# A change to a kernel

A Trainium2 kernel in raw Bass. Each change is traced through the code before it is run; then its result is given, and at the end why.

## The inputs

The reference program's inputs, by name, type and shape:

~~~text
x: float32 [16, 64, 512]
ctx_1024: float32 [16, 1601, 512]
mask_1x1xSxS2_ik0: int32 [1, 1, 64, 1601]
L0_xattn_w_q: float32 [512, 512]
L0_xattn_w_k: float32 [512, 512]
L0_xattn_w_v: float32 [512, 512]
L0_xattn_w_o: float32 [512, 512]
L0_attn_w_qkv: float32 [512, 1536]
L0_attn_b_qkv: float32 [1536]
L0_attn_a_q: float32 [32, 16]
L0_attn_b_q: float32 [16, 32]
L0_attn_a_v: float32 [32, 16]
L0_attn_b_v: float32 [16, 32]
L0_attn_w_proj: float32 [512, 512]
L0_attn_b_proj: float32 [512]
L0_ffn_wg1: float32 [512, 128]
L0_ffn_bg1: float32 [128]
L0_ffn_wg2: float32 [128, 40]
L0_ffn_bg2: float32 [40]
L0_ffn_We: float32 [20, 512, 512]
L0_ffn_be: float32 [20, 512]
~~~

## The kernel

This version passes the check below. Parts that the changes do not touch are left out, as marked.

~~~python
import concourse.bass as bass
from concourse import mybir
from contextlib import ExitStack
class Queue:
    def __init__(self, name):
        self.name = name
        self.items = []
        self.sem = None
        self.count = 0
        self.seen = {}
    def use(self, sem):
        self.sem, self.count, self.seen = sem, 0, {}
    def wait(self, *tokens):
        for t in tokens:
            if t is None:
                continue
            sem, value = t
            if self.seen.get(id(sem), 0) < value:
                self.seen[id(sem)] = value
                self.items.append(("wait", sem, value))
        return self
    def op(self, fn, inc=True):
        if inc:
            self.count += 1
            self.items.append(("op", fn, self.sem))
            return (self.sem, self.count)
        self.items.append(("op", fn, None))
        return None
    def alone(self, fn):
        if self.count:
            self.wait((self.sem, self.count))
        return self.op(fn)
    def dma(self, fn, sem, at):
        at[sem[1]] = at.get(sem[1], 0) + 16
        self.items.append(("dma", fn, sem[0]))
        return (sem[0], at[sem[1]])
    def run(self, eng):
        scopes = []
        for it in self.items:
# ... lines 40 to 55 left out
def perceiver(nc, t, out):
    f32, f32r, i32, u32 = mybir.dt.float32, mybir.dt.float32r, mybir.dt.int32, mybir.dt.uint32
    ALU, ACT, AX = mybir.AluOpType, mybir.ActivationFunctionType, mybir.AxisListType
    NB, H, D, T, CW, SW, NC_, E = 16, 16, 512, 1024, 404, 101, 4, 20
    EPS = 1e-5
    SCALE = 32.0 ** -0.5
    root = ExitStack()
    pe, act, dve, pool, sp = Queue("pe"), Queue("act"), Queue("dve"), Queue("pool"), Queue("sp")
    engines = (pe, act, dve, pool, sp)
    at = {}
    with root:
        def sem(name):
            return root.enter_context(nc.semaphore(name))
        def sb(name, shape, dt=f32, es=root):
            return es.enter_context(nc.sbuf_tensor(name, shape, dt))
        def dsem(name):
            return (sem(name), name)
        pb = [root.enter_context(nc.psum_tensor(f"bank{i}", [128, 512], f32)) for i in range(8)]
        def new_sems(tag):
            for q in engines:
                q.use(sem(f"s_{q.name}{tag}"))
        def load(dst, src, s, after=()):
            sp.wait(*after)
            return sp.dma(lambda e: e.dma_start(dst, src), s, at)
        cst = sb("cst", [128, 384])
        x_sb = sb("x_sb", [128, 8, D])
# ... lines 82 to 84 left out
        ident = cst[:, 0:128]
        iota20 = cst[:, 160:180]
        new_sems("0")
        d_c = dsem("d_c")
        t_cst = load(cst[:, :], t["cst"], d_c)
        def mm3(o, lhs, rhs, start, stop, last=None):
            lh, ll = lhs
            rh, rl = rhs
            pe.op(lambda e: e.matmul(o, lh, rh, start=start, stop=False), inc=False)
            pe.op(lambda e: e.matmul(o, lh, rl, start=False, stop=False), inc=False)
            return pe.op(lambda e: e.matmul(o, ll, rh, start=False, stop=stop), inc=stop)
        def split_rest(dst_lo, src, hi):
            return dve.op(lambda e: e.tensor_tensor(dst_lo, src, hi.bitcast(f32), ALU.subtract))
        def split(raw, hi, lo, t_raw, hi_on=act):
            hi_on.wait(*t_raw)
            if hi_on is act:
                th = act.op(lambda e: e.activation(hi, raw, ACT.Copy))
            else:
                th = hi_on.alone(lambda e: e.tensor_copy(hi, raw))
            dve.wait(th, *t_raw)
            return th, split_rest(lo, raw, hi)
        def layernorm(i, dst, t_x, free, extra=None):
            dve.wait(*t_x)
            a = dve.op(lambda e: e.bn_stats(stats[:, i, :], x_sb[:, i, :]))
            dve.wait(a)
            a = dve.op(lambda e: e.bn_aggr(mv[:, i, :], stats[:, i, :]))
            dve.wait(a)
            a = dve.op(lambda e: e.tensor_scalar(rstd[:, i:i + 1], mv[:, i, 1:2], EPS, None, ALU.add))
            pool.wait(a, t_cst)
            a = pool.alone(lambda e: e.tensor_tensor(rstd[:, i:i + 1], rstd[:, i:i + 1], cst[:, 140:141], ALU.pow))
            if extra is not None:
                dve.wait(a, extra[1])
                a = dve.op(lambda e: e.tensor_tensor(rstd[:, i:i + 1], rstd[:, i:i + 1], extra[0], ALU.mult))
            dve.wait(a, *free)
            return dve.op(lambda e: e.tensor_scalar(dst, x_sb[:, i, :], mv[:, i, 0:1], rstd[:, i:i + 1],
                                                    ALU.subtract, ALU.mult))
        def transposed(i, src, t_src, bank, free, hi, lo):
            pe.wait(*t_src, *free)
            for k in range(4):
                tt = pe.op(lambda e, k=k: e.transpose(bank[:, k * 128:(k + 1) * 128],
                                                      src[:, k * 128:(k + 1) * 128], ident), inc=(k == 3))
            dh = hi[:, :, i * 128:(i + 1) * 128]
            dl = lo[:, :, i * 128:(i + 1) * 128]
            pv = bank[:, :].rearrange("p (k n) -> p k n", k=4)
            act.wait(tt)
            th = act.op(lambda e: e.activation(dh, pv, ACT.Copy))
            dve.wait(th, tt)
            tl = split_rest(dl, pv, dh)
            return th, tl
        acc = sb("acc", [128, NB, 8, 32])
# ... lines 135 to 156 left out
        xt = [sb(f"xt{j}", [128, 4, T], f32r, first) for j in range(2)]
        xn = sb("xn", [128, 2, D], f32, first)
# ... lines 159 to 163 left out
        t_x = [load(x_sb[:, 4 * h:4 * h + 4, :], xv[4 * h:4 * h + 4].rearrange("i p d -> p i d"), d_x[h])
               for h in range(2)]
# ... lines 166 to 198 left out
        regs = {}
        def read_count(q):
            q.wait(t_ids)
            q.items.append(("do", lambda e: regs.__setitem__(q.name, e.value_load(ids[0:1, 4:5], min_val=1,
                                                                                  max_val=4))))
        def read_chunk(j):
            sp.wait(t_ids)
            sp.items.append(("do", lambda e: regs.__setitem__("chunk", e.value_load(ids[0:1, j:j + 1], min_val=0,
                                                                                    max_val=3))))
# ... lines 208 to 213 left out
        t_xt = []
# ... lines 215 to 224 left out
        for hf in range(2):
            for m in range(4):
                bank = pb[n % 3]
                pe.wait(*t_wqs, *t_xt[4 * hf + 3], free_b[n % 3])
                for k in range(4):
                    tt = mm3(bank[:, :], [w[:, k, m * 128:(m + 1) * 128] for w in wq],
# ... lines 231 to 255 left out
        def prepare_ctx(n, b):
            s = n % 2
            sp.wait(*(st["craw"][s] or ()))
            tl = sp.dma(lambda e: e.dma_start(craw[:, s], t["ctx"][b, bass.ds(regs["chunk"], 1)].rearrange(
                "a p k n -> (a p) k n")), d_ctx[s], at)
            pool.wait(tl, st["cfree"][s])
            th = pool.alone(lambda e: e.tensor_copy(chi[:, s], craw[:, s]))
            dve.wait(th, tl, st["cfree"][s])
            tlo = split_rest(clo[:, s], craw[:, s], chi[:, s])
            st["craw"][s] = (th, tlo)
            st["t_split"][n] = (th, tlo)
            pool.wait(t_q, st["qfree"][s], *t_z)
            tq = []
            for r in range(4):
# ... lines 270 to 273 left out
            for th_, dl, src, dh in tq:
                pool.wait(th_)
                tt_ = pool.alone(lambda e, dl=dl, src=src, dh=dh: e.tensor_tensor(dl, src, dh.bitcast(f32),
                                                                               ALU.subtract))
            st["qd"][n] = tt_
        def take_bank():
            i = st["kvn"] % 3
            st["kvn"] += 1
            return i, st["kv"][i]
        def k_part(n, g):
            i, free = take_bank()
            s = n % 2
            pe.wait(*t_wks, *st["t_split"][n], free)
            for k in range(4):
                tt = mm3(pb[i][:, 0:CW], [w[:, k, g * 128:(g + 1) * 128] for w in wk],
                         [chi[:, s, k, :], clo[:, s, k, :]], k == 0, k == 3)
            act.wait(tt, st["K"][g])
            th = act.op(lambda e: e.activation(kk[0][:, g, :], pb[i][:, 0:CW], ACT.Copy))
            dve.wait(tt, th, st["K"][g])
            tl = split_rest(kk[1][:, g, :], pb[i][:, 0:CW], kk[0][:, g, :])
            st["kv"][i] = tl
            return th, tl
        def v_part(n, i4):
            i, free = take_bank()
            s = n % 2
            pe.wait(*t_wvs, free)
            for k in range(4):
                tt = mm3(pb[i][0:SW, :], [c[:, s, k, i4 * SW:(i4 + 1) * SW] for c in (chi, clo)],
                         [w[:, k, :] for w in wv], k == 0, k == 3)
            act.wait(tt, st["V"])
            st["kv"][i] = tv = act.op(lambda e: e.activation(vv[:, i4, :], pb[i][0:SW, :], ACT.Copy))
            st["cfree"][s] = tt
            return tv
# ... lines 307 to 343 left out
                st["T"][u] = te = dve.op(lambda e: e.tensor_copy(dst, bank[0:SW, :]))
            return te
        def pv_part(n, b, p8, te, t_v):
            slot = p8 % 4
            pe.wait(te, *t_v)
            if p8 == 0:
                pe.wait(st["O"])
            for i4 in range(4):
                tt = pe.op(lambda e, i4=i4: e.matmul(pb[7][:, p8 * 64:(p8 + 1) * 64], pt[:, slot, i4, :],
                                                     vv[:, i4, p8 * 64:(p8 + 1) * 64], start=(i4 == 0),
                                                     stop=(i4 == 3)), inc=(i4 == 3))
            st["PT"][slot] = tt
            st["V"] = tt
            return tt
# ... lines 358 to 383 left out
        def segment(seg):
            read_chunk(seg)
            sp.wait(st["capread"], st["cap"])
            if seg == 0:
                sp.wait(t_pe0, t_q, *t_wvs)
            for src, dst in ((t["mask"], mski), (t["excl"], None)):
                if dst is not None:
# ... lines 391 to 441 left out
        for q in engines:
            q.items.append(("do", lambda e: e.drain().then_inc(s_bar, 1)))
        new_sems("1")
        for q in engines:
            q.items.append(("wait", s_bar, 5))
        second.close()
        lasting.close()
        xt = [sb(f"xu{j}", [128, 4, T], f32r) for j in range(2)]
        xn = sb("xm", [128, 2, D])
        raw = sb("raw", [128, 2, 4, D])
        wh = [sb(f"wh{j}", [128, 2, 4, D], f32r) for j in range(2)]
# ... lines 453 to 457 left out
        ws = {"n": 0, "rawfree": [None, None], "whfree": [None, None]}
        def fetch(src):
            n = ws["n"]
            ws["n"] += 1
            s = n % 2
            return s, load(raw[:, s], src, d_raw[s], after=ws["rawfree"][s] or ())
        def weight(src):
            s, tl = fetch(src)
            act.wait(ws["whfree"][s])
            dve.wait(ws["whfree"][s])
            tt = split(raw[:, s], wh[0][:, s], wh[1][:, s], [tl])
            ws["rawfree"][s] = tt
            return s, tt
        bank = {"n": 0, "free": [None] * 3}
        def take(banks=(0, 1, 2)):
            i = bank["n"] % 3
            bank["n"] += 1
            return i, bank["free"][i]
        def heads_to_features(i, t_acc, bias, free):
            bk = pb[5 + i % 2]
            pe.wait(*t_acc, free[i % 2])
            for j in range(4):
                b2, g2 = divmod(j, 2)
                tt = pe.op(lambda e, j=j, b2=b2, g2=g2: e.transpose(
                    bk[:, j * 128:(j + 1) * 128],
                    acc[:, 2 * i + b2, 4 * g2:4 * g2 + 4, :].rearrange("p a c -> p (a c)"), ident), inc=(j == 3))
            src = bk[:, :].rearrange("p (b c q) -> p c b q", b=2, c=4)
            dst = [x[:, :, i * 128:(i + 1) * 128].rearrange("p c (b q) -> p c b q", b=2) for x in xt]
            act.wait(tt)
            if bias is None:
                th = act.op(lambda e: e.activation(dst[0], src, ACT.Copy))
                dve.wait(th, tt)
                tl = split_rest(dst[1], src, dst[0])
            else:
                act.wait(bias[1])
                for c in range(4):
                    th = act.op(lambda e, c=c: e.activation(dst[0][:, c], src[:, c], ACT.Identity,
                                                            bias=bias[0][:, c:c + 1]))
                dve.wait(th, tt, bias[1])
                for c in range(4):
                    tl = dve.op(lambda e, c=c: e.scalar_tensor_tensor(
                        out=dst[1][:, c], in0=src[:, c], scalar=bias[0][:, c:c + 1], in1=dst[0][:, c].bitcast(f32),
                        op0=ALU.add, op1=ALU.subtract))
            free[i % 2] = tl
            return th, tl
        def project(i, s, t_w, t_in, then):
            b_, free = take()
            pe.wait(*t_w, *t_in, free)
            for k in range(4):
                tt = mm3(pb[b_][:, :], [v[:, k, i * 128:(i + 1) * 128] for v in xt], [w[:, s, k, :] for w in wh],
                         k == 0, k == 3)
            bank["free"][b_] = r = then(pb[b_], tt)
            return r
        def feature_major(m, hf, s, t_w, t_in, then):
            b_, free = take()
            pe.wait(*t_w, *t_in, free)
            for k in range(4):
                tt = mm3(pb[b_][:, :], [w[:, s, k, m * 128:(m + 1) * 128] for w in wh],
                         [v[:, k, hf * 512:(hf + 1) * 512] for v in xt], k == 0, k == 3)
            ws["whfree"][s] = tt
            bank["free"][b_] = r = then(pb[b_], tt)
            return r
        def residual(i, bias):
            def then(bk, tt):
                dve.wait(tt)
                r = dve.op(lambda e: e.tensor_tensor(x_sb[:, i, :], x_sb[:, i, :], bk[:, :], ALU.add))
                if bias:
                    dve.wait(r, t_bro)
                    r = dve.op(lambda e: e.tensor_tensor(x_sb[:, i, :], x_sb[:, i, :], bproj, ALU.add))
                return r
            return then
        def norm_all(t_x):
            out_, fx, fb = [], [None, None], [None, None]
            for i in range(8):
                tn = layernorm(i, xn[:, i % 2, :], [t_x[i]], [fx[i % 2]])
                th, tl = transposed(i, xn[:, i % 2, :], [tn], pb[5 + i % 2], [fb[i % 2]], xt[0], xt[1])
                fx[i % 2], fb[i % 2] = th, tl
                out_.append((th, tl))
            return out_
        s_wo, t_wo = weight(t["wo"])
        a = dve.op(lambda e: e.reciprocal(ls[:, :, :], ls[:, :, :]))
        free = [None, None]
        t_x1 = []
        for i in range(8):
            dve.wait(a)
            ta = dve.op(lambda e, i=i: e.tensor_tensor(
                acc[:, 2 * i:2 * i + 2, :, :], acc[:, 2 * i:2 * i + 2, :, :],
                ls[:, 2 * i:2 * i + 2, :].unsqueeze(3).to_broadcast([128, 2, 8, 32]), ALU.mult))
            ti = heads_to_features(i, [ta], None, free)
            t_x1.append(project(i, s_wo, t_wo, ti, residual(i, False)))
        ws["whfree"][s_wo] = (pe.sem, pe.count)
        mid = ExitStack()
        lora = sb("lora", [16, 4, 128], f32, mid)
        mbd = sb("mbd", [128, 2, 128], f32, mid)
        bl = sb("bl", [128, 8], f32, mid)
        qT = sb("qT", [128, 4, T], f32, mid)
        kT = sb("kT", [128, 4, T], f32, mid)
        v2 = sb("v2", [128, 8, D], f32, mid)
        qd = sb("qd", [128, 2, 2, 4, 128], f32, mid)
        p2 = sb("p2", [128, 2, 8, 2, 64], f32, mid)
        pt2 = sb("pt2", [128, 8, 128], f32, mid)
        mx2 = sb("mx2", [128, 2, 16], f32, mid)
        ls2 = sb("ls2", [128, 2, 16], f32, mid)
        t_lo = load(lora[:, :, :], t["lora"], d_b)
        t_z = pool.alone(lambda e: e.memset(qd[:, :, :, :, :], 0.0))
        pe.wait(t_lo)
        for j in range(2):
            tt = pe.op(lambda e, j=j: e.matmul(pb[7][:, j * 128:(j + 1) * 128], lora[:, 2 * j, :],
                                               lora[:, 2 * j + 1, :], start=True, stop=True))
        for j in range(2):
            dve.wait(tt, t_cst)
            a = dve.op(lambda e, j=j: e.tensor_tensor(mbd[:, j, :], pb[7][:, j * 128:(j + 1) * 128], cst[:, 256:384],
                                                      ALU.mult))
            dve.wait(a)
            t_mbd = dve.op(lambda e, j=j: e.tensor_tensor(mbd[:, j, :], mbd[:, j, :], ident, ALU.add))
        pe.wait(t_mbd, t_bro)
        for c in range(4):
            pe.op(lambda e, c=c: e.matmul(pb[7][:, 256 + c:257 + c], mbd[:, 0, :], bcol[:, c:c + 1], start=True,
                                          stop=True), inc=False)
            tt = pe.op(lambda e, c=c: e.matmul(pb[7][:, 260 + c:261 + c], mbd[:, 1, :], bcol[:, 8 + c:9 + c],
                                               start=True, stop=True), inc=(c == 3))
        dve.wait(tt)
        t_bl = dve.op(lambda e: e.tensor_copy(bl[:, :], pb[7][:, 256:264]))
        t_xt = norm_all(t_x1)
        def weight_lora(src, j):
            s, tl = fetch(src)
            for k in range(4):
                b_, free_ = take()
                pe.wait(tl, t_mbd, free_)
                for g in range(4):
                    tt_ = pe.op(lambda e, g=g, k=k, b_=b_: e.matmul(
                        pb[b_][:, g * 128:(g + 1) * 128], raw[:, s, g, k * 128:(k + 1) * 128], mbd[:, j, :],
                        start=True, stop=True), inc=(g == 3))
                act.wait(tt_, ws["whfree"][s])
                th = act.op(lambda e, k=k, b_=b_: e.activation(wh[0][:, s, k, :], pb[b_][:, :], ACT.Copy))
                dve.wait(th, tt_, ws["whfree"][s])
                bank["free"][b_] = tlo = split_rest(wh[1][:, s, k, :], pb[b_][:, :], wh[0][:, s, k, :])
            ws["rawfree"][s] = (tt_,)
            return s, (th, tlo)
        def biased(dst, col, t_col):
            def then(bk, tt):
                act.wait(tt, t_col)
                return act.op(lambda e: e.activation(dst, bk[:, :], ACT.Identity, bias=col))
            return then
        def copied(dst):
            def then(bk, tt):
                act.wait(tt)
                return act.op(lambda e: e.activation(dst, bk[:, :], ACT.Copy))
            return then
        s_, tw = weight_lora(t["w2q"], 0)
# ... lines 608 to 611 left out
        s_, tw = weight(t["w2k"])
# ... lines 613 to 616 left out
        s_, tw = weight_lora(t["w2v"], 1)
        for i in range(8):
            t_v2 = project(i, s_, tw, (), copied(v2[:, i, :]))
        ws["whfree"][s_] = t_lastv = (pe.sem, pe.count)
# ... lines 621 to 623 left out
        t_x2 = []
        for i in range(8):
            s = i % 2
            pool.wait(t_qT, fr2["qd"][s], t_z)
            for b2 in range(2):
                for r in range(4):
# ... lines 630 to 658 left out
            a = dve.op(lambda e, s=s: e.tensor_reduce(ls2[:, s, :], p2[:, s].rearrange("p t b k -> p (t b) k"),
                                                      AX.X, ALU.add))
            dve.wait(a)
            t_rl = dve.op(lambda e, s=s: e.reciprocal(ls2[:, s, :], ls2[:, s, :]))
            ev = []
            for h in range(2):
                pe.wait(te, fr2["T"][h])
                for j in range(4):
                    tt = pe.op(lambda e, h=h, j=j, s=s: e.transpose(
                        pb[5 + h][:, j * 128:(j + 1) * 128],
                        p2[:, s, 4 * h + j].rearrange("p b k -> p (b k)"), ident), inc=(j == 3))
                dst = pt2[:, 4 * h:4 * h + 4, :].rearrange("p a c -> p (a c)")
                if h:
                    act.wait(tt, fr2["pt2"])
                    w_ = act.op(lambda e, dst=dst, h=h: e.activation(dst, pb[5 + h][:, :], ACT.Copy))
                else:
                    dve.wait(tt, fr2["pt2"])
                    w_ = dve.op(lambda e, dst=dst, h=h: e.tensor_copy(dst, pb[5 + h][:, :]))
                fr2["T"][h] = w_
                ev.append(w_)
            fr2["p2"][s] = tt
            t_acc = []
            for b2 in range(2):
                bk = pb[(7, 2)[b2]]
                pe.wait(*ev, t_v2, t_bl, fr2["O"][b2], bank["free"][2])
                for p8 in range(8):
                    r = slice(64 * b2, 64 * b2 + 64)
                    tt = pe.op(lambda e, p8=p8, r=r, bk=bk, i=i: e.matmul(
                        bk[:, p8 * 64:(p8 + 1) * 64], pt2[r, p8, :], v2[r, i, p8 * 64:(p8 + 1) * 64],
                        start=True, stop=True), inc=(p8 == 7))
                fr2["pt2"] = tt
                ov = bk[:, :].rearrange("p (t c) -> p t c", t=8)
                lv = ls2[:, s, :].rearrange("p (t b) -> p t b", b=2)
                dve.wait(tt, t_rl)
                for h in range(2):
                    r = slice(64 * h, 64 * h + 64)
                    w_ = dve.op(lambda e, r=r, h=h, b2=b2, i=i, ov=ov, lv=lv: e.tensor_tensor(
                        acc[r, 2 * i + b2, :, :], ov[r, :, 32 * h:32 * h + 32],
                        lv[r, :, b2:b2 + 1].to_broadcast([64, 8, 32]), ALU.mult))
                fr2["O"][b2] = w_
                t_acc.append(w_)
            pe.wait(t_lastv)
            fr2["T"] = list(fr2["T"])
            ti = heads_to_features(i, t_acc + [fr2["T"][i % 2]], (bl[:, 4:8], t_bl), fr2["h"])
            fr2["T"][i % 2] = ti[1]
            b_ = i % 2
            pe.wait(*t_wp, *ti, bank["free"][b_])
            for k in range(4):
                tt = mm3(pb[b_][:, :], [v[:, k, i * 128:(i + 1) * 128] for v in xt],
                         [w[:, s_wp, k, :] for w in wh], k == 0, k == 3)
            bank["free"][b_] = tr = residual(i, True)(pb[b_], tt)
            t_x2.append(tr)
        ws["whfree"][s_wp] = tt
        bank["free"][2] = fr2["O"][1]
        mid.close()
        g1raw = sb("g1raw", [128, 4, 128])
        g1 = [sb(f"g1{j}", [128, 4, 128], f32r) for j in range(2)]
        gw = sb("gw", [128, 24])
        be = sb("be", [E, D])
        hT = sb("hT", [128, T])
        pr = sb("pr", [128, 8, E])
        gt = sb("gt", [128, 8, E])
        mg = sb("mg", [128, 8, 8])
        mi = sb("mi", [128, 8, 8], u32)
        mf = sb("mf", [128, 8, 8])
        sg = sb("sg", [128, 8])
        gT = sb("gT", [E, T])
        dve.wait(t_x2[7])
        d_g = [dsem(f"d_g{i}") for i in range(3)]
        t_g1 = load(g1raw[:, :, :], t["wg1"], d_g[0], after=[t_x2[7]])
        t_gw = load(gw[:, :], t["wg2"], d_g[1])
        t_be = load(be[:, :], t["be"], d_g[2])
        act.wait(t_x2[7])
        t_g1s = split(g1raw[:, :, :], g1[0][:, :, :], g1[1][:, :, :], [t_g1])
        t_xt = norm_all(t_x2)
        for hf in range(2):
            b_, fr_ = take()
            pe.wait(*t_g1s, *t_xt[4 * hf + 3], fr_)
            for k in range(4):
                tt = mm3(pb[b_][:, :], [w[:, k, :] for w in g1], [v[:, k, hf * 512:(hf + 1) * 512] for v in xt],
                         k == 0, k == 3)
            act.wait(tt, t_gw)
            bank["free"][b_] = t_h = act.op(lambda e, b_=b_, hf=hf: e.activation(
                hT[:, hf * 512:(hf + 1) * 512], pb[b_][:, :], ACT.Gelu, bias=gw[:, 20:21]))
        pe.wait(t_h, t_gw)
        for i in range(8):
            tt = pe.op(lambda e, i=i: e.matmul(pb[7][:, i * E:(i + 1) * E], hT[:, i * 128:(i + 1) * 128],
                                               gw[:, 0:20], start=True, stop=True), inc=(i == 7))
        dve.wait(tt, t_bro)
        lg = pb[7][:, 0:8 * E].rearrange("p (i e) -> p i e", e=E)
        a = dve.op(lambda e: e.tensor_tensor(pr[:, :, :], lg, bg2.unsqueeze(1).to_broadcast([128, 8, E]), ALU.add))
        dve.wait(a)
        a = dve.op(lambda e: e.tensor_reduce(sg[:, :], pr[:, :, :], AX.X, ALU.max))
        dve.wait(a)
        a = dve.op(lambda e: e.tensor_tensor(pr[:, :, :], pr[:, :, :],
                                             sg[:, :].unsqueeze(2).to_broadcast([128, 8, E]), ALU.subtract))
        act.wait(a)
        a = act.op(lambda e: e.activation(pr[:, :, :], pr[:, :, :], ACT.Exp))
        dve.wait(a)
        a = dve.op(lambda e: e.tensor_reduce(sg[:, :], pr[:, :, :], AX.X, ALU.add))
        dve.wait(a)
        a = dve.op(lambda e: e.reciprocal(sg[:, :], sg[:, :]))
        dve.wait(a)
        a = dve.op(lambda e: e.tensor_tensor(pr[:, :, :], pr[:, :, :],
                                             sg[:, :].unsqueeze(2).to_broadcast([128, 8, E]), ALU.mult))
        dve.wait(a)
        for i in range(8):
            a = dve.op(lambda e, i=i: e.max(out=mg[:, i, :], in_=pr[:, i, :]))
        dve.wait(a)
        for i in range(8):
            a = dve.op(lambda e, i=i: e.max_index(mi[:, i, :], mg[:, i, :], pr[:, i, :]))
        dve.wait(a)
        a = dve.op(lambda e: e.tensor_copy(mf[:, :, :], mi[:, :, :]))
        dve.wait(a)
        for i in range(8):
            a = dve.op(lambda e, i=i: e.tensor_scalar(gt[:, i, :], iota20, mf[:, i, 0:1], None, ALU.is_equal))
        dve.wait(a)
        for i in range(8):
            a = dve.op(lambda e, i=i: e.scalar_tensor_tensor(out=gt[:, i, :], in0=iota20, scalar=mf[:, i, 1:2],
                                                             in1=gt[:, i, :], op0=ALU.is_equal, op1=ALU.add))
        dve.wait(a)
        t_gt = dve.op(lambda e: e.tensor_tensor(gt[:, :, :], gt[:, :, :], pr[:, :, :], ALU.mult))
        pe.wait(t_gt)
        for hf in range(2):
            for j in range(4):
                i = 4 * hf + j
                tt = pe.op(lambda e, i=i, j=j, hf=hf: e.transpose(pb[5 + hf][0:E, j * 128:(j + 1) * 128],
                                                                  gt[:, i, :], ident), inc=(j == 3))
            dve.wait(tt)
            t_gT = dve.op(lambda e, hf=hf: e.tensor_copy(gT[:, hf * 512:(hf + 1) * 512], pb[5 + hf][0:E, :]))
        t_y = []
        for i in range(8):
            b_, fr_ = take()
            pe.wait(t_gT, t_be, fr_)
            tt = pe.op(lambda e, i=i, b_=b_: e.matmul(pb[b_][:, :], gT[:, i * 128:(i + 1) * 128], be[:, :],
                                                      start=True, stop=True))
            bank["free"][b_] = r_ = residual(i, False)(pb[b_], tt)
            t_y.append(r_)
        def gated(i, x_):
            def then(bk, tt):
                dve.wait(tt, t_y[i])
                t_y[i] = dve.op(lambda e: e.scalar_tensor_tensor(
                    out=x_sb[:, i, :], in0=bk[:, :], scalar=gt[:, i, x_:x_ + 1], in1=x_sb[:, i, :], op0=ALU.mult,
                    op1=ALU.add))
                return t_y[i]
            return then
        d_out = dsem("d_out")
        nxt = weight(t["We"][0])
        for x_ in range(E):
            s_, tw = nxt
            if x_ + 1 < E:
                nxt = weight(t["We"][x_ + 1])
            for i in range(8):
                r_ = project(i, s_, tw, (), gated(i, x_))
                if x_ == E - 1:
                    sp.wait(r_)
                    t_o = sp.dma(lambda e, i=i: e.dma_start(out.rearrange("(i b) q d -> i (b q) d", b=2)[i],
                                                            x_sb[:, i, :]), d_out, at)
            ws["whfree"][s_] = (pe.sem, pe.count)
        sp.wait(t_o)
        block = root.enter_context(nc.Block())
        @block.sync
        def _(eng):
            sp.run(eng)
        @block.gpsimd
        def _(eng):
            pool.run(eng)
        @block.scalar
        def _(eng):
            act.run(eng)
        @block.vector
        def _(eng):
            dve.run(eng)
        @block.tensor
        def _(eng):
            pe.run(eng)
def kernel(**inputs):
    import numpy as _np
    import concourse.bacc as _bacc
    from concourse import mybir as _mybir
    from concourse.bass_utils import run_bass_kernel_spmd as _run
    v = {k: _np.asarray(a) for k, a in inputs.items()}
    NC, CW, K = 4, 404, 1601
    lead = NC * CW - K
    def kmajor(w):
        return w.reshape(4, 128, -1).transpose(1, 0, 2)
    ctx = _np.concatenate([_np.zeros((16, lead, 512), _np.float32), v["ctx_1024"]], 1)
    mask = _np.concatenate([_np.zeros((64, lead), _np.int32), v["mask_1x1xSxS2_ik0"][0, 0]], 1)
    excl = _np.zeros((NC, 128, CW), _np.float32)
    excl[0, :, :lead] = -3e38
    cst = _np.zeros((128, 384), _np.float32)
    cst[:, 0:128] = _np.eye(128)
    cst[0:4, 128:132] = _np.eye(4)
    cst[0:4, 132:136] = _np.triu(_np.ones((4, 4)))
    cst[0, 136:140] = _np.arange(4)
    cst[:, 140] = -0.5
    cst[:, 160:180] = _np.arange(20)
    cst[:, 256:384] = 2.0 * _np.kron(_np.eye(4), _np.ones((32, 32)))
    def heads(w):
        return w.reshape(2, 4, 2, 32, -1).transpose(1, 3, 0, 2, 4).reshape(128, 4, -1)
    wqkv, bqkv = v["L0_attn_w_qkv"], v["L0_attn_b_qkv"]
    bro = _np.zeros((128, 568), _np.float32)
    bro[:, 0:512] = v["L0_attn_b_proj"]
    bro[:, 512:516] = bqkv[0:512].reshape(4, 128).T
    bro[:, 516:520] = bqkv[512:1024].reshape(4, 128).T
    bro[:, 520:524] = heads(bqkv[1024:1536])[:, :, 0]
    bro[:, 528:548] = v["L0_ffn_bg2"][:20]
    wg2 = _np.zeros((128, 24), _np.float32)
    wg2[:, 0:20] = v["L0_ffn_wg2"][:, :20]
    wg2[:, 20] = v["L0_ffn_bg1"]
    lora = _np.stack([_np.tile(v["L0_attn_a_q"].T, (1, 4)), _np.tile(v["L0_attn_b_q"], (1, 4)),
                      _np.tile(v["L0_attn_a_v"].T, (1, 4)), _np.tile(v["L0_attn_b_v"], (1, 4))], 1)
    arrays = {
        "x": v["x"],
        "ctx": ctx.reshape(16, NC, CW, 4, 128).transpose(0, 1, 4, 3, 2),
        "mask": mask.reshape(64, NC, CW).transpose(1, 0, 2),
        "excl": excl,
        "cst": cst,
        "bro": bro,
        "wq": kmajor(v["L0_xattn_w_q"].T),
        "wk": kmajor(v["L0_xattn_w_k"].T),
        "wv": kmajor(v["L0_xattn_w_v"].T),
        "wo": heads(v["L0_xattn_w_o"].T),
        "w2q": kmajor(wqkv[:, 0:512].T),
        "w2k": kmajor(wqkv[:, 512:1024]),
        "w2v": kmajor(wqkv[:, 1024:1536].T),
        "wproj": heads(v["L0_attn_w_proj"]),
        "lora": lora,
        "wg1": kmajor(v["L0_ffn_wg1"]),
        "wg2": wg2,
        "be": v["L0_ffn_be"],
        "We": v["L0_ffn_We"].reshape(20, 4, 128, 512).transpose(0, 2, 1, 3),
    }
    nc = _bacc.Bacc("TRN2", target_bir_lowering=False, num_devices=1)
    fed, t = {}, {}
    for name, a in arrays.items():
        a = _np.ascontiguousarray(a)
        fed[f"in_{name}"] = a
        t[name] = nc.dram_tensor(f"in_{name}", a.shape, _mybir.dt.from_np(a.dtype), kind="ExternalInput").ap()
    out = nc.dram_tensor("out_0_dram", (16, 64, 512), _mybir.dt.float32, kind="ExternalOutput").ap()
    perceiver(nc, t, out)
    r = _run(nc, [fed], core_ids=[0])
    return r.results[0]["out_0_dram"]
~~~

## The check

Each version is built for the chip and then run in the instruction-level simulator with its race detector on. The run must end, and the outputs must be finite and agree with the reference within bounds. A version can fail by a data race, a semaphore race, a deadlock, NaN or inf, wrong values, a read of memory that it has not written, or a refusal by the build. The simulator fills memory that was never written with NaN and refuses most reads of bytes that still belong to an earlier tile.

## Change 1, to the kernel above

~~~diff
--- before.py
+++ after.py
@@ -526,14 +526,27 @@
                     r = dve.op(lambda e: e.tensor_tensor(x_sb[:, i, :], x_sb[:, i, :], bproj, ALU.add))
                 return r
             return then
-        def norm_all(t_x):
+        def norm_all(t_x, keep=None):
             out_, fx, fb = [], [None, None], [None, None]
             for i in range(8):
-                tn = layernorm(i, xn[:, i % 2, :], [t_x[i]], [fx[i % 2]])
-                th, tl = transposed(i, xn[:, i % 2, :], [tn], pb[5 + i % 2], [fb[i % 2]], xt[0], xt[1])
+                dst = xn[:, i % 2, :] if keep is None else keep[:, i, :]
+                tn = layernorm(i, dst, [t_x[i]], [fx[i % 2]])
+                th, tl = transposed(i, dst, [tn], pb[5 + i % 2], [fb[i % 2]], xt[0], xt[1])
                 fx[i % 2], fb[i % 2] = th, tl
                 out_.append((th, tl))
             return out_
+        zero = sb("zero", [128, D])
+        d_z = dsem("d_z")
+        t_zero = pool.alone(lambda e: e.memset(zero[:, :], 0.0))
+        sp.wait(t_zero)
+        for j in range(5):
+            t_xg0 = sp.dma(lambda e, j=j: e.dma_start(
+                t["xg"][7 * j * 128:7 * (j + 1) * 128, :].rearrange("(a p) n -> p a n", p=128),
+                zero[:, :].unsqueeze(1).to_broadcast([128, 7, D])), d_z, at)
+        for j in range(3):
+            t_xg0 = sp.dma(lambda e, j=j: e.dma_start(
+                t["yg"][(E + 5 * j) * 128:(E + 5 * j + 5) * 128, :].rearrange("(a p) n -> p a n", p=128),
+                zero[:, :].unsqueeze(1).to_broadcast([128, 5, D])), d_z, at)
         s_wo, t_wo = weight(t["wo"])
         a = dve.op(lambda e: e.reciprocal(ls[:, :, :], ls[:, :, :]))
         free = [None, None]
@@ -723,14 +736,36 @@
         mf = sb("mf", [128, 8, 8])
         sg = sb("sg", [128, 8])
         gT = sb("gT", [E, T])
+        m1 = sb("m1", [128, 8, E])
+        m2 = sb("m2", [128, 8, E])
+        sel = sb("sel", [128, 8, E])
+        pre = sb("pre", [128, 9, E])
+        sl = sb("sl", [128, 8, E])
+        sm2 = sb("sm2", [128, 8, E])
+        sf = sb("sf", [128, 2, 8])
+        si = sb("si", [128, 2, 8], u32)
+        sm = sb("sm", [E, 10])
+        orep = sb("orep", [E, 128])
+        ob = sb("ob", [128, 60])
+        jc = sb("jc", [1, 15, E])
+        jf = sb("jf", [1, 16])
+        ji = sb("ji", [1, 16], i32)
+        cs2 = sb("cs2", [128, 660])
+        wr = sb("wr", [128, 5, 4, D])
+        xi = sb("xi", [128, 3, D])
+        xo = [sb(f"xo{j}", [128, 2, 4, 128], f32r) for j in range(2)]
+        yo = xn
+        yga = wr[:, 0:2].rearrange("p r (a c) n -> p (r a) c n", c=2)
         dve.wait(t_x2[7])
         d_g = [dsem(f"d_g{i}") for i in range(3)]
         t_g1 = load(g1raw[:, :, :], t["wg1"], d_g[0], after=[t_x2[7]])
         t_gw = load(gw[:, :], t["wg2"], d_g[1])
         t_be = load(be[:, :], t["be"], d_g[2])
+        t_cs2 = load(cs2[:, :], t["cs2"], dsem("d_cs2"))
         act.wait(t_x2[7])
         t_g1s = split(g1raw[:, :, :], g1[0][:, :, :], g1[1][:, :, :], [t_g1])
-        t_xt = norm_all(t_x2)
+        xall = acc[:, :, :, :].rearrange("p b t c -> p (b t c)").rearrange("p (i n) -> p i n", i=8)
+        t_xt = norm_all(t_x2, xall)
         for hf in range(2):
             b_, fr_ = take()
             pe.wait(*t_g1s, *t_xt[4 * hf + 3], fr_)
@@ -771,13 +806,72 @@
         a = dve.op(lambda e: e.tensor_copy(mf[:, :, :], mi[:, :, :]))
         dve.wait(a)
         for i in range(8):
-            a = dve.op(lambda e, i=i: e.tensor_scalar(gt[:, i, :], iota20, mf[:, i, 0:1], None, ALU.is_equal))
-        dve.wait(a)
+            a = dve.op(lambda e, i=i: e.tensor_scalar(m1[:, i, :], iota20, mf[:, i, 0:1], None, ALU.is_equal))
+            a = dve.op(lambda e, i=i: e.tensor_scalar(m2[:, i, :], iota20, mf[:, i, 1:2], None, ALU.is_equal))
+        dve.wait(a)
+        t_sel = dve.op(lambda e: e.tensor_tensor(sel[:, :, :], m1[:, :, :], m2[:, :, :], ALU.add))
+        dve.wait(t_sel)
+        a = t_sel
+        dve.op(lambda e: e.memset(pre[:, 0, :], 0.0))
+        a = dve.op(lambda e: e.tensor_copy(pre[:, 1, :], sel[:, 0, :]))
+        for i in range(1, 8):
+            dve.wait(a)
+            a = dve.op(lambda e, i=i: e.tensor_tensor(pre[:, i + 1, :], pre[:, i, :], sel[:, i, :], ALU.add))
+        t_gt = dve.op(lambda e: e.tensor_tensor(gt[:, :, :], sel[:, :, :], pr[:, :, :], ALU.mult))
+        upper, ones = cs2[:, 0:128], cs2[:, 128:256]
+        tri, ks, e128, esh, jg = cs2[0:E, 256:296], cs2[0:E, 300:307], cs2[:, 320:340], cs2[:, 340:360], \
+            cs2[0:1, 360:660]
+        pe.wait(a, t_sel, t_cs2)
+        pe.op(lambda e: e.matmul(pb[7][:, 0:160], upper, sel[:, :, :].rearrange("p i e -> p (i e)"), start=True,
+                                 stop=False), inc=False)
+        pe.op(lambda e: e.matmul(pb[7][:, 0:160], ones, pre[:, 0:8, :].rearrange("p i e -> p (i e)"), start=False,
+                                 stop=True), inc=False)
+        t_pos = pe.op(lambda e: e.matmul(pb[3][0:E, 0:1], pre[:, 8, :], ones[:, 0:1], start=True, stop=True))
+        dve.wait(t_pos, t_cs2)
+        a = dve.op(lambda e: e.tensor_copy(sm[0:E, 8:9], pb[3][0:E, 0:1]))
+        dve.wait(a)
+        a = dve.op(lambda e: e.tensor_scalar(sm[0:E, 0:7], ks, sm[0:E, 8:9], None, ALU.is_lt))
+        dve.wait(a)
+        a = dve.op(lambda e: e.tensor_reduce(sm[0:E, 9:10], sm[0:E, 0:7], AX.X, ALU.add))
+        dve.wait(a)
+        a = dve.op(lambda e: e.tensor_scalar(orep[:, :], ones[0:E, :], sm[0:E, 9:10], None, ALU.mult))
+        pe.wait(a)
+        a = pe.op(lambda e: e.matmul(pb[4][:, 0:40], orep[:, :], tri, start=True, stop=True))
+        dve.wait(a)
+        a = dve.op(lambda e: e.tensor_copy(ob[:, 0:40], pb[4][:, 0:40]))
+        dve.wait(a)
+        a = dve.op(lambda e: e.scalar_tensor_tensor(out=ob[:, 40:60], in0=ob[:, 0:20], scalar=128.0, in1=esh,
+                                                    op0=ALU.mult, op1=ALU.add))
+        b0 = dve.op(lambda e: e.tensor_tensor(jc[:, :, :], ob[0:1, 20:40].unsqueeze(1).to_broadcast([1, 15, E]),
+                                              jg.rearrange("p (j e) -> p j e", e=E), ALU.is_le))
+        dve.wait(a, b0)
+        posv = pb[7][:, 0:160].rearrange("p (i e) -> p i e", e=E)
+        a = dve.op(lambda e: e.tensor_scalar(sl[:, :, :], posv, 128.0, None, ALU.is_ge))
+        b0 = dve.op(lambda e: e.tensor_reduce(jf[:, 0:15], jc[:, :, :], AX.X, ALU.add))
+        dve.wait(a)
+        a = dve.op(lambda e: e.tensor_tensor(sl[:, :, :], sl[:, :, :],
+                                             ob[:, 40:60].unsqueeze(1).to_broadcast([128, 8, E]), ALU.mult))
+        dve.wait(a, b0)
+        a = dve.op(lambda e: e.tensor_tensor(sl[:, :, :], sl[:, :, :], posv, ALU.add))
+        b0 = dve.op(lambda e: e.tensor_scalar(ji[:, 0:15], jf[:, 0:15], float(E - 1), None, ALU.min))
+        t_ji = dve.op(lambda e: e.tensor_copy(ji[:, 15:16], ob[0:1, 39:40]))
+        dve.wait(a)
+        a = dve.op(lambda e: e.tensor_tensor(sl[:, :, :], sl[:, :, :],
+                                             e128.unsqueeze(1).to_broadcast([128, 8, E]), ALU.add))
+        dve.wait(a)
+        for m_, col in ((m1, 0), (m2, 1)):
+            a = dve.op(lambda e, m_=m_: e.tensor_tensor(sm2[:, :, :], m_[:, :, :], sl[:, :, :], ALU.mult))
+            dve.wait(a)
+            a = dve.op(lambda e, col=col: e.tensor_reduce(sf[:, col, :], sm2[:, :, :], AX.X, ALU.add))
+            dve.wait(a)
+        t_slot = dve.op(lambda e: e.tensor_copy(si[:, :, :], sf[:, :, :]))
+        d_sc, d_ga = dsem("d_sc"), dsem("d_ga")
+        pool.wait(t_slot, t_xg0, t_xt[7][0])
         for i in range(8):
-            a = dve.op(lambda e, i=i: e.scalar_tensor_tensor(out=gt[:, i, :], in0=iota20, scalar=mf[:, i, 1:2],
-                                                             in1=gt[:, i, :], op0=ALU.is_equal, op1=ALU.add))
-        dve.wait(a)
-        t_gt = dve.op(lambda e: e.tensor_tensor(gt[:, :, :], gt[:, :, :], pr[:, :, :], ALU.mult))
+            for c in range(2):
+                t_sc = pool.dma(lambda e, i=i, c=c: e.indirect_dma_start(
+                    out=t["xg"][:, :], out_offset=bass.IndirectOffsetOnAxis(ap=si[:, c, i:i + 1], axis=0),
+                    in_=xall[:, i, :], in_offset=None), d_sc, at)
         pe.wait(t_gt)
         for hf in range(2):
             for j in range(4):
@@ -794,27 +888,109 @@
                                                       start=True, stop=True))
             bank["free"][b_] = r_ = residual(i, False)(pb[b_], tt)
             t_y.append(r_)
-        def gated(i, x_):
-            def then(bk, tt):
-                dve.wait(tt, t_y[i])
-                t_y[i] = dve.op(lambda e: e.scalar_tensor_tensor(
-                    out=x_sb[:, i, :], in0=bk[:, :], scalar=gt[:, i, x_:x_ + 1], in1=x_sb[:, i, :], op0=ALU.mult,
-                    op1=ALU.add))
-                return t_y[i]
-            return then
+        R = 5
+        d_we = [dsem(f"d_we{i}") for i in range(R)]
+        d_xi = [dsem(f"d_xi{i}") for i in range(3)]
+        d_yo = [dsem(f"d_yo{i}") for i in range(2)]
+        fe = {"raw": [None] * R, "xi": [None] * 3, "xo": [None, None], "yo": [None] * 2, "T": [t_gT, t_gT],
+              "wh": [ws["whfree"][0], ws["whfree"][1]], "y": [None, None]}
+        ybank = [pb[3], pb[4]]
+        fe["y"] = [t_slot, t_slot]
+        def expert_weight(n, src, free=()):
+            r = n % R
+            sp.wait(*(fe["raw"][r] or ()), *free)
+            return sp.dma(lambda e: e.dma_start(wr[:, r], src(e)), d_we[r], at)
+        def expert_tokens(n):
+            r = n % 3
+            sp.wait(t_sc, fe["xi"][r])
+            return sp.dma(lambda e: e.dma_start(xi[:, r, :], t["xg"][n * 128:(n + 1) * 128, :]), d_xi[r], at)
+        def prepare(n, tw_, tx_):
+            s_, r, h = n % 2, n % R, n % 2
+            act.wait(tw_, fe["wh"][s_])
+            th = act.op(lambda e: e.activation(wh[0][:, s_], wr[:, r], ACT.Copy))
+            dve.wait(th, tw_, fe["wh"][s_])
+            tl = split_rest(wh[1][:, s_], wr[:, r], wh[0][:, s_])
+            fe["raw"][r] = (th, tl)
+            bk = pb[5 + h]
+            pe.wait(tx_, fe["T"][h])
+            for k in range(4):
+                tt = pe.op(lambda e, k=k: e.transpose(bk[:, k * 128:(k + 1) * 128],
+                                                      xi[:, n % 3, k * 128:(k + 1) * 128], ident), inc=(k == 3))
+            fe["xi"][n % 3] = tt
+            pv = bk[:, :].rearrange("p (k n) -> p k n", k=4)
+            act.wait(tt, fe["xo"][h])
+            xh = act.op(lambda e: e.activation(xo[0][:, h], pv, ACT.Copy))
+            dve.wait(xh, tt, fe["xo"][h])
+            fe["T"][h] = xl = split_rest(xo[1][:, h], pv, xo[0][:, h])
+            return th, tl, xh, xl
+        def block_of(n, ready):
+            s_ = n % 2
+            pe.wait(*ready, fe["y"][s_])
+            for k in range(4):
+                tt = mm3(ybank[s_][:, :], [v[:, s_, k, :] for v in xo], [w[:, s_, k, :] for w in wh], k == 0, k == 3)
+            fe["wh"][s_] = fe["xo"][s_] = tt
+            act.wait(tt, fe["yo"][n % 2])
+            fe["y"][s_] = ty = act.op(lambda e: e.activation(yo[:, n % 2, :], ybank[s_][:, :], ACT.Copy))
+            sp.wait(ty)
+            fe["yo"][n % 2] = sp.dma(lambda e: e.dma_start(t["yg"][n * 128:(n + 1) * 128, :], yo[:, n % 2, :]),
+                                     d_yo[n % 2], at)
+        we_tok = {n: expert_weight(n, lambda e, n=n: t["We"][n], free=[t_x2[7]]) for n in range(R)}
+        xi_tok = {n: expert_tokens(n) for n in range(2)}
+        ready = prepare(0, we_tok[0], xi_tok[0])
+        for n in range(E):
+            if n + 2 < E:
+                xi_tok[n + 2] = expert_tokens(n + 2)
+            nxt = prepare(n + 1, we_tok[n + 1], xi_tok[n + 1]) if n + 1 < E else None
+            if n + R < E:
+                we_tok[n + R] = expert_weight(n + R, lambda e, n=n: t["We"][n + R])
+            block_of(n, ready)
+            ready = nxt
+        for q in engines:
+            q.wait(t_ji)
+            q.items.append(("do", lambda e, q=q: regs.__setitem__(q.name, e.value_load(
+                ji[0:1, 15:16], min_val=0, max_val=15))))
+        for j in range(15):
+            n = E + j
+            for q in engines:
+                q.items.append(("if", lambda e, q=q, j=j: regs[q.name] > j))
+            sp.items.append(("do", lambda e, j=j: regs.__setitem__("x", e.value_load(
+                ji[0:1, j:j + 1], min_val=0, max_val=E - 1))))
+            tw_ = expert_weight(n, lambda e: t["We"][bass.ds(regs["x"], 1)].rearrange("a p k n -> (a p) k n"))
+            tx_ = expert_tokens(n)
+            block_of(n, prepare(n, tw_, tx_))
+            sp.wait(fe["yo"][n % 2])
+        for j in range(15):
+            for q in engines:
+                q.items.append(("endif",))
+        s_bar2 = sem("s_bar2")
+        for d in d_yo:
+            sp.items.append(("wait", d[0], 8 * E))
+        for q in engines:
+            q.items.append(("do", lambda e: e.drain().then_inc(s_bar2, 1)))
+        new_sems("2")
+        for q in engines:
+            q.items.append(("wait", s_bar2, 5))
+        d_ga = [dsem(f"d_ga{i}") for i in range(4)]
         d_out = dsem("d_out")
-        nxt = weight(t["We"][0])
-        for x_ in range(E):
-            s_, tw = nxt
-            if x_ + 1 < E:
-                nxt = weight(t["We"][x_ + 1])
-            for i in range(8):
-                r_ = project(i, s_, tw, (), gated(i, x_))
-                if x_ == E - 1:
-                    sp.wait(r_)
-                    t_o = sp.dma(lambda e, i=i: e.dma_start(out.rearrange("(i b) q d -> i (b q) d", b=2)[i],
-                                                            x_sb[:, i, :]), d_out, at)
-            ws["whfree"][s_] = (pe.sem, pe.count)
+        gf = [None] * 4
+        for i in range(8):
+            r = i % 4
+            pool.wait(gf[r])
+            for c in range(2):
+                tg = pool.dma(lambda e, i=i, c=c, r=r: e.indirect_dma_start(
+                    out=yga[:, r, c, :], out_offset=None, in_=t["yg"][:, :],
+                    in_offset=bass.IndirectOffsetOnAxis(ap=si[:, c, i:i + 1], axis=0)), d_ga[r], at)
+            dve.wait(tg)
+            a = dve.op(lambda e, i=i, r=r: e.scalar_tensor_tensor(
+                out=x_sb[:, i, :], in0=yga[:, r, 0, :], scalar=mg[:, i, 0:1], in1=x_sb[:, i, :], op0=ALU.mult,
+                op1=ALU.add))
+            dve.wait(a)
+            gf[r] = a = dve.op(lambda e, i=i, r=r: e.scalar_tensor_tensor(
+                out=x_sb[:, i, :], in0=yga[:, r, 1, :], scalar=mg[:, i, 1:2], in1=x_sb[:, i, :], op0=ALU.mult,
+                op1=ALU.add))
+            sp.wait(a)
+            t_o = sp.dma(lambda e, i=i: e.dma_start(out.rearrange("(i b) q d -> i (b q) d", b=2)[i],
+                                                    x_sb[:, i, :]), d_out, at)
         sp.wait(t_o)
         block = root.enter_context(nc.Block())
         @block.sync
@@ -854,6 +1030,15 @@
     cst[:, 140] = -0.5
     cst[:, 160:180] = _np.arange(20)
     cst[:, 256:384] = 2.0 * _np.kron(_np.eye(4), _np.ones((32, 32)))
+    cs2 = _np.zeros((128, 660), _np.float32)
+    cs2[:, 0:128] = _np.triu(_np.ones((128, 128)), 1)
+    cs2[:, 128:256] = 1.0
+    cs2[0:20, 256:276] = _np.triu(_np.ones((20, 20)), 1)
+    cs2[0:20, 276:296] = _np.triu(_np.ones((20, 20)))
+    cs2[0:20, 300:307] = 128.0 * _np.arange(1, 8)
+    cs2[:, 320:340] = 128.0 * _np.arange(20)
+    cs2[:, 340:360] = 128.0 * (19 - _np.arange(20))
+    cs2[:, 360:660] = _np.repeat(_np.arange(15), 20)
     def heads(w):
         return w.reshape(2, 4, 2, 32, -1).transpose(1, 3, 0, 2, 4).reshape(128, 4, -1)
     wqkv, bqkv = v["L0_attn_w_qkv"], v["L0_attn_b_qkv"]
@@ -874,6 +1059,7 @@
         "mask": mask.reshape(64, NC, CW).transpose(1, 0, 2),
         "excl": excl,
         "cst": cst,
+        "cs2": cs2,
         "bro": bro,
         "wq": kmajor(v["L0_xattn_w_q"].T),
         "wk": kmajor(v["L0_xattn_w_k"].T),
@@ -895,6 +1081,8 @@
         a = _np.ascontiguousarray(a)
         fed[f"in_{name}"] = a
         t[name] = nc.dram_tensor(f"in_{name}", a.shape, _mybir.dt.from_np(a.dtype), kind="ExternalInput").ap()
+    for name in ("xg", "yg"):
+        t[name] = nc.dram_tensor(f"scratch_{name}", (35 * 128, 512), _mybir.dt.float32, kind="Internal").ap()
     out = nc.dram_tensor("out_0_dram", (16, 64, 512), _mybir.dt.float32, kind="ExternalOutput").ap()
     perceiver(nc, t, out)
     r = _run(nc, [fed], core_ids=[0])
~~~

### Trace

1. The hunks in order.
   - `norm_all` gains `keep`.
   - New `zero` tile and `d_z`; eight DMAs zero `xg` and the tail of `yg`.
   - About twenty SBUF tiles follow `mid.close()`, with aliases `yo = xn`, `yga` over `wr`, and `xall` over `acc`.
   - Routing uses DVE plus banks 7, 3 and 4.
   - Sixteen pool scatters go on `d_sc`.
   - Expert blocks rotate `wr` (5), `xi` (3), and `xo`, `yo`, `wh` (2 each), using banks 3 to 6.
   - Fifteen nested conditional blocks follow, then barrier `s_bar2`, new semaphores, and gathers on four `d_ga`.
   - The host adds `cs2` and two internal DRAM tensors.

2. Does SBUF hold it? Per partition:
   - Printed long-lived tiles: cst 1536, x_sb 16384, acc 16384, xu 32768, xm 4096, raw 16384, wh 32768, total 120320.
   - zero adds 2048. Inferred allocations for bro (2272), ls (512) and stats/mv/rstd (288) bring this to 125440.
   - Existing tiles after `mid`: 18560.
   - New tiles: m1, m2, sel, sl, sm2 3200; pre 720; sf and si 128; sm 40; orep 512; ob 240; jc 1200; jf and ji 128; cs2 2640; wr 40960; xi 6144; xo 8192; total 64104.
   - The sum is 208104. The Trainium skill's SBUF page gives about 208 KiB usable, so over 4000 bytes remain. Some allocations are in left-out lines, so a small doubt stays.

3. Zeroing. Five copies of seven 128-row blocks cover all 35 blocks of `xg`. Three copies of five starting at block 20 cover `yg` 20..34. All eight share `d_z`, but only the final value 128 is waited on, through `pool.wait(t_slot, t_xg0, t_xt[7][0])`. The full count means all have landed. The source waits on `t_zero`.

4. Is `xall` safe over `acc`? Slice i is 512 floats, exactly `acc[:, 2i:2i+2]`. Before this, `dve.wait(t_x2[7])` follows the last projection, which follows the last `heads_to_features` transpose. Nothing writes `acc` afterwards. The scatter waits for `t_xt[7][0]`: ACT followed PE, which followed DVE's eighth layernorm. All eight slices are therefore written.

5. Do new tiles overwrite live `mid` bytes? `wr` loads carry `free=[t_x2[7]]`; `cs2` follows the SP wait for `t_x2[7]`. ACT and DVE wait for it too. `xi` waits for `t_sc`, which is later still. That DVE token follows the attention chain.

6. Routing arithmetic. The strict upper triangle is already transposed as lhsT, so row m sums rows k < m. `pre[:, 0:8]` through `ones` adds the earlier tiles, giving an exclusive position per expert.
   - `pre[:, 8, :]` gives counts. `128*(1..7) < count` gives extra blocks: 0 for 128, 1 for 129, 7 for 1024.
   - The sum over 2048 assignments cannot exceed 15.
   - For position 128, expert e, the slot is `128 + 128*excl + 128*(19-e) + 128*e*1 = 128*(20+excl)`, the first row of its first extra block. For position 127 the mask removes the correction and the slot is `128*e+127`.
   - `jc` counts inclusive sums `<= j`, which is the owner of extra block j. `min` bounds unused entries at 19.

7. DVE read-after-write in routing. `dve.wait(a)` stands between each `pre` addition. `sl`'s first reader of `ob[:, 40:60]` is after `dve.wait(a, b0)`; `jf` is waited before `ji`. `sm2` is rewritten only after the reduction token. Every DVE operation has at most one PSUM input, `posv`.

8. Banks in routing. PE's overwrite of bank 7 waits for `a`, later than the logits read. DVE reads bank 7 while PE may transpose `gt` into bank 5 or 6, which are other banks. Banks 3 and 4 are read by DVE before `t_slot`, and `block_of` waits for `fe["y"] = [t_slot, t_slot]`. The open group in bank 7 has start on its first matmul only and nothing else enters that bank between.

9. Scatter. Sixteen writes into `xg` have no mutual waits. Is that a race? Each selected pair has a distinct expert position, and extra blocks are disjoint by `excl`, so rows never repeat. A detector judging by the declared whole-tensor pattern could object; printed lines cannot settle that. Every token read waits for 256 on `d_sc`.

10. Pipeline, first trips. Before the loop, weights 0..4 and tokens 0, 1 load, and block 0 is prepared.
    - Trip 0: token 2; prepare 1 in slot 1; weight 5 waits `fe["raw"][0]`, set by prepare 0; block 0 writes bank 3.
    - Trip 7: token 9 reuses `xi` 0 after the transposes of block 6; prepare 8 writes `wh` 0 after block 6; weight 12 reuses `wr` 2 after prepare 7; block 7 uses bank 4 after ACT read block 5.
    - Trip 19: no prefetch, block 19.
    
    Every wait names earlier issued work, so no cycle appears.

11. Shared DMA semaphores. Each `d_we` slot is reissued only after ACT and DVE consumed it, each `d_xi` after PE, and each `d_yo` because ACT waits for the old store before writing `yo`. So no two DMAs are in flight on one of these semaphores.

12. Conditional part. All endifs come together, so scopes nest; a wait deduplicated by `seen` inside block j is used only inside deeper blocks. Python counts may run past the executed increments, but does later code use them? `new_sems("2")` resets engine tokens, and the `d_yo` wait is literal: ten stores each times 16 is 160 = `8 * E`. Stores taken inside a branch are waited there by `sp.wait(fe["yo"][n % 2])`. `ji` is loaded after `t_ji`. The run lines for "if" are left out.

13. Barrier and gather. SP drains after both stores complete; every engine waits for 5. Gathers overwrite `wr` 0 and 1 after that. `yga` has shape `[128, 4, 2, 512]`; two gathers per slot raise its semaphore to 32, both waited. At i = 4 the slot waits `gf[0]`, the second combine. Unused `yg` rows are never indexed. `mg` columns 0 and 1 are the matching probabilities. Output stores wait for `a`, and the final wait is 128.

14. Legality. Gathers and scatters are on GpSimd, as the Trainium skill's DMA page requires for indirect transfers. Fifteen nested scopes and repeated `value_load` consume registers in a way the printed lines do not bound.

15. Weighing. No ordering fault, wrong index or deadlock was found. The riskiest access is the dynamic scatter with its later block reads, closed by `sp.wait(t_sc, fe["xi"][r])` and unique slots. Remaining risks are a conservative race report over the scatters, tight space, and registers. The forecast is a pass.

Verdict before the run: it passes the check (chance of passing: 75 in 100).

### Result

The version passed the check.

## Why change 1 passed

A near version failed with a semaphore race:

~~~text
SemaphoreRace: Activation (I-5887) waits for semaphore $139 d_yo >= 288, which can be met by SP (I-741) (incremented it to 288) and also by SP (I-743) (incremented it to 304): on hardware the wait may pass after either.
~~~

From that version to this one:

~~~diff
--- before.py
+++ after.py
@@ -544,4 +544,8 @@
                 t["xg"][7 * j * 128:7 * (j + 1) * 128, :].rearrange("(a p) n -> p a n", p=128),
                 zero[:, :].unsqueeze(1).to_broadcast([128, 7, D])), d_z, at)
+        for j in range(3):
+            t_xg0 = sp.dma(lambda e, j=j: e.dma_start(
+                t["yg"][(E + 5 * j) * 128:(E + 5 * j + 5) * 128, :].rearrange("(a p) n -> p a n", p=128),
+                zero[:, :].unsqueeze(1).to_broadcast([128, 5, D])), d_z, at)
         s_wo, t_wo = weight(t["wo"])
         a = dve.op(lambda e: e.reciprocal(ls[:, :, :], ls[:, :, :]))
@@ -888,5 +892,5 @@
         d_we = [dsem(f"d_we{i}") for i in range(R)]
         d_xi = [dsem(f"d_xi{i}") for i in range(3)]
-        d_yo = dsem("d_yo")
+        d_yo = [dsem(f"d_yo{i}") for i in range(2)]
         fe = {"raw": [None] * R, "xi": [None] * 3, "xo": [None, None], "yo": [None] * 2, "T": [t_gT, t_gT],
               "wh": [ws["whfree"][0], ws["whfree"][1]], "y": [None, None]}
@@ -930,5 +934,5 @@
             sp.wait(ty)
             fe["yo"][n % 2] = sp.dma(lambda e: e.dma_start(t["yg"][n * 128:(n + 1) * 128, :], yo[:, n % 2, :]),
-                                     d_yo, at)
+                                     d_yo[n % 2], at)
         we_tok = {n: expert_weight(n, lambda e, n=n: t["We"][n], free=[t_x2[7]]) for n in range(R)}
         xi_tok = {n: expert_tokens(n) for n in range(2)}
@@ -960,5 +964,6 @@
                 q.items.append(("endif",))
         s_bar2 = sem("s_bar2")
-        sp.items.append(("wait", d_yo[0], 16 * E))
+        for d in d_yo:
+            sp.items.append(("wait", d[0], 8 * E))
         for q in engines:
             q.items.append(("do", lambda e: e.drain().then_inc(s_bar2, 1)))
~~~

It could most easily have broken at the stores of expert results. Block n+1's store may be issued while block n's is still in flight.

In the near version every store incremented one `d_yo`. `act.wait(tt, fe["yo"][n % 2])` then waits for a running total that a neighbouring store can help to reach. The message names `d_yo >= 288`, met by I-741 or by I-743, which raises it to 304. Since 288 = 18 × 16, the wait is likely block 19's, I-741 store 17 and I-743 store 18. Why it named this wait and no earlier one is not shown.

The rule comes from the message and from the Trainium skill's DMA page: with two DMAs in flight on one semaphore, early engine completions of the later one can fill the earlier one's count. ACT could then overwrite `yo` while store 17 still reads it; that damage is not run.

Here `d_yo[n % 2]` gives each `yo` slot its own semaphore. Store n waits for `ty`, and ACT produced `ty` only after store n−2 had completed, so one store at most is in flight per semaphore. The drain follows suit: ten stores per parity, 10 × 16 = 160 = `8 * E`.

The trace in hindsight. The forecast was right. Step 11 decided it: it closed `d_yo` by the wait ACT makes before writing `yo`, the very place where the near version failed. Step 12 rightly recounted 160. One detail of step 7 is inexact: `posv` is not the only PSUM input, since DVE also copies from `pb[3]` and `pb[4]`; its limit of one PSUM input per operation holds. 

Step 2 rested partly on inferred sizes: bro, ls, stats, mv and rstd are allocated in left-out lines. Its printed sums recount correctly to 208104, with over 4000 bytes to spare. Step 12 left the handling of "if" in `run` open, and step 14 the register demand.

The result settles, for this build and simulator, the doubts over space, registers and a conservative report on the sixteen scatters. It does not settle a run on a chip.

To carry over. When a change keeps two DMA stores in flight from rotating buffers, check that each slot has its own semaphore and that the slot's next store is issued only after its previous one was waited on. Then recount any literal drain value per semaphore.
